# A change to a kernel

A Trainium2 kernel in raw Bass. Each change is traced through the code before it is run; then its result is given, and at the end why.

## The inputs

From the reference program:

~~~python
kernel_name = 'mk_gnn_resnorm_d2_gnn_r8_118ed0'
~~~

The reference program's inputs, by name, type and shape:

~~~text
x: float32 [6250, 256]
src: int32 [106250]
dst: int32 [106250]
edge_weight: float32 [106250]
edge_weight_n2: float32 [106250]
L0_gnn_gamma: float32 [256]
L0_gnn_beta: float32 [256]
L0_gnn_W_in: float32 [256, 256]
L0_gnn_b_in: float32 [256]
L0_gnn_W_out: float32 [256, 256]
L0_gnn_b_out: float32 [256]
L0_gnn_W_x2i: float32 [512, 512]
L0_gnn_b_x2i: float32 [512]
L0_gnn_W_h2h: float32 [256, 512]
L1_gnn_weight: float32 [256, 256]
L1_gnn_bias: float32 [256]
~~~

## The kernel

This version passes the check below. Parts that the changes do not touch are left out, as marked.

~~~python
import concourse.bass as bass
import concourse.mybir as mybir
from contextlib import ExitStack
P = 128
N, D, E = 6250, 256, 106250
NT = -(-N // P)
NTP = NT + 1
FULL = N // P
TAIL = N - FULL * P
CPG = 4
GE = CPG * P
NG = -(-(E // GE + NT) // 8) * 8
# ... lines 13 to 24 left out
FIRST = 20
GATES = 3
RING = 4
LAST_ROWS = 8
LAST_HOTS = 6
LAST_SUMS = 4
PARTS = E // GE + NT
GATHERED = NG_PLAIN
FREED = GATHERED - LAST_ROWS
UNIT_BITS = 9
FIRST_END = E // GE
EPS = 1e-5
F32 = mybir.dt.float32
BF16 = mybir.dt.bfloat16
I32 = mybir.dt.int32
ALU = mybir.AluOpType
ACT = mybir.ActivationFunctionType
AX = mybir.AxisListType
class Chain:
    def __init__(self, engine, semaphore, base=0):
        self.engine, self.semaphore, self.base, self.n = engine, semaphore, base, 0
    def __call__(self, instruction):
        instruction.then_inc(self.semaphore, 1)
        self.n += 1
        self.engine.wait_ge(self.semaphore, self.base + self.n)
def need(engine, semaphore, value):
    if not isinstance(value, int) or value > 0:
        engine.wait_ge(semaphore, value)
def is_tile(t):
    return not isinstance(t, int) or 0 <= t < NT
def over_tiles(engine, step, after=0, lag=1, turn=2):
    peeled = -(-lag // turn)
    for t in range(turn * peeled):
        step(t, t % turn)
    with engine.Fori(peeled, FULL // turn) as i:
        for s in range(turn):
            step(turn * i + s, s)
    for t in range(FULL, FULL + 1 + after):
        step(t, t % turn)
def gnn_program(nc, x, src, dst, edge_weight, edge_weight_n2, gamma, beta, w_in, b_in, w_out, b_out,
                w_x2i, b_x2i, w_h2h, w_l1, b_l1, out):
    ctx = ExitStack()
    with ctx:
        def sb(name, shape, dt=F32):
            return ctx.enter_context(nc.sbuf_tensor(name, shape, dt))
        def dram(name, shape, dt=F32):
            return nc.dram_tensor(name, shape, dt, kind="Internal").ap()
        class Semaphores(dict):
            def __missing__(self, name):
                self[name] = ctx.enter_context(nc.semaphore(name))
                return self[name]
        S = Semaphores()
        const_rows = dram("const_rows", [2, 2 * D])
        x1_table = dram("x1_table", [NT * P, D])
        group_row = dram("group_row", [NG], I32)
# ... lines 80 to 85 stand in the diff
        COLUMNS_W = 4 * D + 7 * NC
        arena = sb("arena", [P, COLUMNS_W + X_AT + 4160])
        columns, work = arena[:, 0:COLUMNS_W], arena[:, COLUMNS_W:COLUMNS_W + X_AT + 4160]
        def area(at, shape, dt=F32):
            n = 1
            for d in shape:
                n *= d
            v = work[:, at:at + n]
            if len(shape) == 2:
                v = v.rearrange("p (a b) -> p a b", b=shape[1])
            elif len(shape) == 3:
                v = v.rearrange("p (a b c) -> p a b c", b=shape[1], c=shape[2])
            return v if dt == F32 else v.bitcast(dt)
        flat_c = node_c[:, :, :].rearrange("p t d -> p (t d)")
        def part_c(k, n=1):
            return flat_c[:, k * NC:(k + n) * NC]
        win, mask, scan, rank, half_win, half_unit, upper_half, win_b = (part_c(k) for k in range(8))
        mask_i, scan_i = mask.bitcast(I32), scan.bitcast(I32)
        win_m, scan_m, rank_m, half_win_m, upper_m = (v[:, 0:NM] for v in (win, scan, rank, half_win, upper_half))
        mask_im, scan_im = mask_i[:, 0:NM], scan_i[:, 0:NM]
        kept, rest_cnt = sb("kept", [P, NX]), sb("rest_cnt", [P, NTP // 2])
        rest_code = kept[:, :]
        rec = part_c(8, 4).rearrange("p (c k) -> p c k", k=4)
        reload = part_c(8, 4).rearrange("p (h q k) -> p h q k", h=2, k=4)
        rec_put = sb("rec_put", [P, RING, 4])
        wio = columns[:, 0:4 * D].rearrange("p (k n) -> p k n", k=2)
        slot_f, src_f, place = (columns[:, 4 * D + k * NC:4 * D + (k + 1) * NC] for k in range(3))
        slot, src_id = slot_f.bitcast(I32), src_f.bitcast(I32)
        raw_si, raw_di = area(0, [NC], I32), area(NC, [NC], I32)
        raw_place = slot_f
        raw = [area(2 * NC, [NC]), half_unit, area(X_AT - 2 * NC, [NC]), area(X_AT - NC, [NC])]
        carried = columns[:, 4 * D + 3 * NC:4 * D + 7 * NC].rearrange("p (c k) -> p c k", k=RW)
        BACK_W = 2 * CPG * PARTS
        back = columns[:, 0:BACK_W].rearrange("p (c k) -> p c k", k=2)
        wx = sb("wx", [P, 4, 2 * D])
        wh = sb("wh", [P, 2, 2 * D])
        back_id = wh[:, :, :].rearrange("p k n -> p (k n)").bitcast(I32)[:, 0:2 * NU]
        w1 = sb("w1", [P, 2, D])
        gamma_b, beta_b, b1_b = sb("gamma_b", [P, D]), sb("beta_b", [P, D]), sb("b1_b", [P, D])
        place_lines = w1[:, :, :].rearrange("p k d -> p (k d)").bitcast(BF16)
        ident_lines = b1_b[:, 0:P // 2].bitcast(BF16)
        bias_b = sb("bias_b", [P, 4 * D])
        bio_b, bx_b = bias_b[:, 0:2 * D], bias_b[:, 2 * D:4 * D]
        mean_b, scale_b = sb("mean_b", [P, D]), sb("scale_b", [P, D])
        eps_c = sb("eps_c", [P, 1])
        dev = sb("dev", [P, 2])
        ident, ones, upper = sb("ident", [P, P]), sb("ones", [P, P]), sb("upper", [P, P])
        iota = sb("iota", [P, P])
        iota_w = sb("iota_w", [P, NTP])
        iota_u = flat_c[:, 12 * NC:12 * NC + NU]
# ... lines 136 to 143 left out
        free_row = tile_tabs[0:1, 0:FREED].bitcast(I32)
        basew, diag = sb("basew", [P, NTP]), sb("diag", [P, NTP])
        endcol = sb("endcol", [P, 1])
        unit_id = row_of(10, 0)
        endcol_g = sb("endcol_g", [P, 1])
        part_wins = sb("part_wins", [1, PARTS // 4], I32)
        two_dests = sb("two_dests", [1, NU // 2], I32)
        dlow, dhigh = sb("dlow", [P, 2]), sb("dhigh", [P, 2])
        dlowi, dwini = sb("dlowi", [P, 2], I32), sb("dwini", [P, 2], I32)
        wide, widest = sb("wide", [P, 2]), sb("widest", [P, 1])
        flag = sb("flag", [1, 1], I32)
        low_tab = sb("low_tab", [1, NG], I32)
        low_two = sb("low_two", [1, NG // 2], I32)
        four_wins = sb("four_wins", [1, NU // 4], I32)
        wins_f = part_c(11)[0:1, 0:NU // 4]
        parts_f = part_c(11)[0:1, 2 * P:2 * P + PARTS // 4]
        pair_row = sb("pair_row", [1, NU // 2], I32)
        zeros = sb("zeros", [P, 1, MW])
        stage = sb("stage", [P, RING, CPG], I32)
        bn6, mv, rstd = sb("bn6", [P, 2, 6]), sb("mv", [P, 4, 2]), sb("rstd", [P, 4, 1])
        mv_all, rstd_all = kept[:, 0:2 * NT].rearrange("p (t k) -> p t k", k=2), kept[:, 2 * NT:3 * NT]
        big = area(0, [RING, CPG, MW])
        hot_at = RING * CPG * MW
        hot = area(hot_at, [2, CPG, P])
        hot_b = [area(hot_at + 1024 + k * GE, [CPG, P]) for k in range(2)] + [v.rearrange("p (a b) -> p a b", b=P) for v in (bio_b, bx_b)]
        hot_w = area(hot_at + 1024, [2, CPG, P])
        hot_ahead = area(hot_at + 4928, [GE])
        tab = area(hot_at + 2048, [RING, D])
        extra = hot_at + 3584
        cx, cg, ct = (area(extra + a, [n]) for a, n in ((0, D), (D, 3 * D), (4 * D, D)))
        pair = area(hot_at + 2048, [RING, 4, MW])
        gates_in = columns[:, 8 * D:8 * D + GATES * 4 * D].rearrange("p (k n) -> p k n", k=GATES)
        ub, gb = area(2048, [2, 2 * D]), area(3072, [2, 2 * D])
        st = area(hot_at, [2, 4, P])
        node_rows = area(hot_at + 2048, [2, D])
        result = wx[:, :, :].rearrange("p k (u d) -> p (k u) d", d=D)
        xn, hn = area(hot_at + 1024, [2, D]), area(hot_at + 1536, [2, D])
        shifted = area(hot_at + 1024, [2, 2 * D])
        mean_t = area(hot_at + 2048, [2, P])
        turned = area(hot_at + 1024, [4, 2, P])
        last_hot = [hot[:, k, :, :] for k in range(2)] + [area(hot_at + 2304 + k * GE, [CPG, P]) for k in range(LAST_HOTS - 2)]
        last_rows = arena[:, BACK_W:BACK_W + LAST_ROWS * CPG * D].rearrange("p (k c) -> p k c", k=LAST_ROWS)
        assert LAST_ROWS & LAST_ROWS - 1 == 0 and BACK_W <= 4 * D + NC and BACK_W + LAST_ROWS * CPG * D <= COLUMNS_W + 2048
        assert PARTS % (4 * RING) == 0 and PARTS <= NG
        slot_row = low_tab[0:1, 0:PARTS]
        parts_i, parts_n = (area(hot_at + 4928 + k * PARTS, [PARTS])[0:1, :] for k in range(2))
        xs, xt = area(X_AT, [RING, 2 * D]), area(X_AT + 3904, [D])
        shift_t, bio_t, w_t = area(X_AT + 2048, [2, P]), area(X_AT + 2304, [4, P]), area(X_AT + 2880, [8, P])
        const_row = xs[0:1, 2:4, :]
        in_sums = node_a[:, :, :].rearrange("p t d -> p (t d)").rearrange("p (k n) -> p k n", k=2)
# ... lines 194 to 199 stand in the diff
            return hot[:, h, :, :].rearrange("p a b -> p (a b)")
        def halves(v):
            return v.rearrange("p (k n) -> p k n", k=2)
        def bank(name, n=1):
            return ctx.enter_context(nc.psum_tensor(name, [P, n * 2 * D], F32))
        banks23, banks67 = bank("ps23", 2), bank("ps67", 2)
        ps = [bank("ps0"), bank("ps1")] + [banks23[:, k * 2 * D:(k + 1) * 2 * D] for k in range(2)] + [bank("ps4"), bank("ps5")]
        ps += [banks67[:, k * 2 * D:(k + 1) * 2 * D] for k in range(2)]
        unit, picked = banks23[:, 0:NM], banks67[:, 0:NM]
        numbers_in, numbers_out = banks67[:, NM:NM + P], ps[6][:, D + P:2 * D]
        def tile_of(table, t, d=D):
            return table[:, bass.ds(t, 1), 0:d].rearrange("p o d -> p (o d)")
        def row_view(v):
            return v.rearrange("(o n) -> o n", o=1)
        edges = ((src, raw_si, "ends_loaded"), (dst, raw_di, "ends_loaded"),
                 (edge_weight, raw[2], "weight_loaded"), (edge_weight_n2, raw[3], "weight_loaded"))
        PLAIN, ALL = NG_PLAIN // RING, NG // RING
        PAIRS = NU // 2
        def pairs_of(g):
            done = [(n * PAIRS + RING * (PLAIN - FIRST) - 1) // (RING * (PLAIN - FIRST)) for n in (g - RING * FIRST, g + 1 - RING * FIRST)]
            return list(range(max(done[0], 0), min(done[1], PAIRS)))
        PACKED = NTP // 2
        LOW_BITS, WIN_BITS = 13, 6
        RANKED = 14
# ... lines 224 to 229 stand in the diff
        SUMMED = FULL // (2 * RING)
        SQUARED = SUMMED + 1 + FULL // 4
        SHIFTS = SQUARED + 5
        XPAIRS = FULL // 2
        X_SHIFT = 1 + XPAIRS // RING
        PREP = RANKED
        BATCHES = -(-NT // RING)
        TURN_LAG, WEIGH_LAG, FINAL_LAG = 2, 3, 4
        def final_sum(t):
            return ps[6 + t % 2][:, 0:D]
        def whole_by(t):
            return FIRST_END + t
        def finals_of(g, lag):
            return [t for t in range(NT) if min(whole_by(t) + lag, LAST) == g]
        def batch(b):
            return range(b * RING, min((b + 1) * RING, NT))
        message_units = messages.rearrange("(n p j) c -> n p (j c)", p=P, j=UR // P)
        def units_of(engine, q):
            v = engine.value_load(pair_row[0:1, bass.ds(q, 1)]).with_bounds(min_val=0, max_val=(NU - NT) * (1 + (1 << UNIT_BITS)))
            return [(v & ((1 << UNIT_BITS) - 1)).with_bounds(min_val=0, max_val=NU - NT),
                    (v >> UNIT_BITS).with_bounds(min_val=0, max_val=NU - NT)]
        def scales_of(g):
            return [b for b in range(BATCHES) if batch(b)[-1] in finals_of(g - 1, FINAL_LAG)]
        block = ctx.enter_context(nc.Block())
        @block.sync
        def _(sp):
            sp.wait_ge(S["pads_set"], 1)
            full2 = (E - P * GE) // GE
            even = full2 // 16 * 16
            for a, to, loaded in edges:
                v = to.rearrange("p (h q) -> p h q", h=2)
                rows = a[0:(P + full2) * GE].rearrange("(g q) -> g q", q=GE)
                sp.dma_start(v[:, 0, :], rows[0:P, :]).then_inc(S[loaded], 16)
                sp.dma_start(v[0:even, 1, :], rows[P:P + even, :]).then_inc(S[loaded], 16)
            sp.wait_ge(S["flagged"], 1)
            general = nc.sync.value_load(flag[0:1, 0:1], min_val=0, max_val=1)
            with sp.If(general):
                sp.wait_ge(S["re_empty"], 1)
                for g in range(NG // 16):
                    sp.dma_start(records[g * 16 * GE:(g + 1) * 16 * GE, :].rearrange("(p q) k -> p (q k)", p=P),
                                 rec[:, 0:16 * GE // P, :].rearrange("p q k -> p (q k)")).then_inc(S["re_cleared"], 16)
                sp.wait_ge(S["re_put"], 16 * NC)
                rv = records.rearrange("(h g q) k -> h g (q k)", h=2, q=GE)
                for hh in range(2):
                    sp.dma_start(reload[:, hh, :, :].rearrange("p q k -> p (q k)"), rv[hh]).then_inc(S["re_loaded"], 16)
            sp.wait_ge(S["lows"], 1)
            sp.dma_start(group_row.rearrange("(h g) -> g h", h=2), dlowi[:, :],
                         allow_slow_non_contiguous=True).then_inc(S["low_tabs"], 16)
            sp.wait_ge(S["low_tabs"], 16)
            sp.dma_start(low_tab[:, :], row_view(group_row)).then_inc(S["low_tabs"], 16)
            sp.wait_ge(S["low_tabs"], 32)
            def x_load(q, s):
                sp.dma_start(xs[:, s, :].rearrange("p (t d) -> p t d", t=2),
                             x[2 * q * P:(2 * q + 2) * P, :].rearrange("(t p) d -> p t d", p=P)).then_inc(S[f"xs_loaded{s}"], 16)
            sp.dma_start(xt[0:TAIL, :], x[FULL * P:N, :]).then_inc(S["xt_loaded"], 16)
            for q in range(XPAIRS):
                need(sp, S["x_used"], q - RING + 1)
                x_load(q, q % RING)
            for q in range(XPAIRS):
                need(sp, S["x_used"], XPAIRS - RING + q + 1 if q < RING else 0)
                need(sp, S["x_sq_used"], q - RING + 1)
                x_load(q, q % RING)
            sp.wait_ge(S["const_made"], 1)
            sp.dma_start(const_rows.rearrange("(o k) n -> o (k n)", o=1), const_row.rearrange("p k n -> p (k n)")).then_inc(S["const_moved"], 16)
            sp.wait_ge(S["const_moved"], 16)
            def out_loads(g, s):
                need(sp, S["out_mm"], g - RING + 1)
                r = nc.sync.value_load(low_tab[0:1, bass.ds(g, 1)]).with_bounds(min_val=0, max_val=N - P)
                sp.dma_start(tab[:, s, :], x[bass.ds(r, P), :]).then_inc(S[f"out_load{s}"], 16)
            def out_turn(i, first=False):
                for s in range(RING):
                    out_loads(RING * i + s, s)
                    if first and s == 1:
                        sp.wait_ge(S["prep_mm"], 4)
                        sp.dma_start(cx, x[0:P, :]).then_inc(S["cx_loaded"], 16)
                        sp.wait_ge(S["slots_ready"], 1)
                        sp.dma_start(in_w_row.rearrange("p (k d) -> p k d", d=D),
                                     zeros[0:1, :, 0:D].broadcast_to([1, NTP * P // D, D])).then_inc(S["row_cleared"], 16)
                    if s == (3 if first else 2) and is_tile(i):
                        sp.wait_ge(S["c_h"], i + 1)
                        sp.wait_ge(S["c_turned"], i + 1)
                        if isinstance(i, int) and i + 1 == FULL:
                            sp.dma_start(cx[0:TAIL, :], x[FULL * P:N, :]).then_inc(S["cx_loaded"], 16)
                        elif is_tile(i + 1):
                            sp.dma_start(cx, x[bass.ds((i + 1) * P, P), :]).then_inc(S["cx_loaded"], 16)
                    if s == 3 and is_tile(i):
                        sp.wait_ge(S["c_sum"], i + 1)
                        sp.dma_start(gate_rows[bass.ds(i * P, P), :], cg).then_inc(S["c_stored"], 16)
            out_turn(0, first=True)
            for i in range(1, FULL - 1):
                out_turn(i)
            for i in range(FULL - 1, PLAIN):
                out_turn(i)
            with sp.If(general):
# ... lines 324 to 329 stand in the diff
                for k in range(RING):
                    sp.wait_ge(S[f"sent{k}"], 16 * CPG * ALL)
            def back_load(q, k):
                need(sp, S["back_mm"], 2 * (q - RING + 1))
                need(sp, S["back_kept"], 2 * (q - RING + 1))
                units = units_of(nc.sync, q)
                for u in range(2):
                    sp.dma_start(pair[:, k, 2 * u:2 * u + 2, :].rearrange("p j c -> p (j c)"),
# ... lines 338 to 343 stand in the diff
            def gates_load(t, s):
                need(sp, S["gate_sums"], t - GATES + 1)
                need(sp, S["xn_made"], t - GATES + 1)
                sp.dma_start(gates_in[:, s, 0:3 * D], gate_rows[bass.ds(t * P, P), :]).then_inc(S[f"gates_load{s}"], 16)
                if isinstance(t, int) and t == FULL:
                    sp.dma_start(gates_in[0:TAIL, s, 3 * D:4 * D], x[FULL * P:N, :]).then_inc(S[f"gates_load{s}"], 16)
                else:
                    sp.dma_start(gates_in[:, s, 3 * D:4 * D], x[bass.ds(t * P, P), :]).then_inc(S[f"gates_load{s}"], 16)
            sp.wait_ge(S["w_turned"], 1)
            sp.dma_start(w1[:, :, :], w_l1.rearrange("(k p) n -> p k n", p=P)).then_inc(S["weights"], 16)
            sp.dma_start(b1_b[:, :], row_view(b_l1).broadcast_to([P, D])).then_inc(S["weights"], 16)
            sp.wait_ge(S["c_stored"], 16 * NT)
            sp.wait_ge(S["sums_done"], 1)
            sp.dma_start(const_b.rearrange("p k n -> p (k n)"),
                         const_rows.rearrange("(o k) n -> o (k n)", o=1).broadcast_to([P, 4 * D])).then_inc(S["const_moved"], 16)
            def x1_store(k, n=SPAN):
                sp.wait_ge(S["x1_made"], k * SPAN + n)
                sp.dma_start(x1_table[bass.ds(k * (SPAN * P), n * P), :].rearrange("(t p) d -> p t d", p=P),
                             node_c[:, bass.ds(k * SPAN, n), 0:D]).then_inc(S["x1_stored"], 16)
            for t in range(3 * SPAN):
                gates_load(t, t % GATES)
            with sp.Fori(3, SPANS) as i:
                for s in range(SPAN):
                    gates_load(SPAN * i + s, s % GATES)
                    if s == SPAN - 1:
                        x1_store(i - 3)
            gates_load(FULL, 0)
            for k in range(SPANS - 3, SPANS - 1):
                x1_store(k)
            x1_store(SPANS - 1, SPAN + 1)
            for g in range(GATHERED):
                sp.wait_ge(S[f"second_rows{g % LAST_ROWS}"], (g // LAST_ROWS + 1) * 16 * CPG)
                sp.sem_inc(S["second_landed"], 1)
                if 0 <= g - 3 < FREED:
                    done = nc.sync.value_load(free_row[0:1, g - 3:g - 2], min_val=1, max_val=LAST)
                    sp.wait_ge(S["second_mm"], done)
                    sp.sem_inc(S["second_freed"], 1)
            sp.wait_ge(S["result_stored0"], 16 * (BATCHES // 2 + 2))
            sp.wait_ge(S["result_stored1"], 16 * (BATCHES // 2))
        @block.gpsimd
        def _(pool):
            link = Chain(pool, S["constants"])
            nc.gpsimd.memset(ones[:, :], 1.0)
            link(nc.gpsimd.memset(ident[:, :], 0.0))
            link(nc.gpsimd.affine_select(out=ident[:, :], in_=ident[:, :], compare_op=ALU.not_equal, fill=1.0,
                                         base=0, pattern=[[-1, P]], channel_multiplier=1))
            link(nc.gpsimd.affine_select(out=upper[:, :], in_=ones[:, :], compare_op=ALU.is_gt, fill=0.0,
                                         base=0, pattern=[[1, P]], channel_multiplier=-1))
            nc.gpsimd.memset(zeros[:, :, :], 0.0)
            nc.gpsimd.memset(eps_c[:, :], EPS)
# ... lines 394 to 422 left out
            for g in range(RING * FIRST):
                if g >= RING:
                    pool.wait_ge(S["in_mm"], g - RING + 1)
# ... lines 426 to 440 left out
            for g in range(RING * FIRST, NG_PLAIN):
                if g < RING * (FIRST + 1):
                    pool.wait_ge(S[f"sent{g % RING}"], 16 * CPG * PLAIN)
                else:
                    pool.wait_ge(S["in_mm"], g - RING + 1)
# ... lines 446 to 480 left out
        def _(act):
# ... lines 482 to 495 left out
            for d, s in ((wio[:, :, 0:D], w_in.rearrange("(k p) n -> p k n", p=P)),
# ... lines 497 to 499 left out
                         (gamma_b[:, :], row_view(gamma).broadcast_to([P, D])),
                         (beta_b[:, :], row_view(beta).broadcast_to([P, D])),
                         (bio_b[:, 0:D], row_view(b_in).broadcast_to([P, D])),
                         (bio_b[:, D:2 * D], row_view(b_out).broadcast_to([P, D])),
                         (bx_b, row_view(b_x2i).broadcast_to([P, 2 * D]))):
# ... lines 505 to 528 left out
            nc.scalar.activation(ident_lines, ident[:, :], ACT.Copy)
# ... lines 530 to 560 left out
            for i in range(PREP + 5, FIRST - 1):
                scale_turn(i)
            for s in range(RING - 1):
                in_scale(FIRST - 1, s)
# ... lines 565 to 582 left out
            in_scale(FIRST - 1, RING - 1)
# ... lines 584 to 606 left out
            act.wait_ge(S["w_turned"], 1)
# ... lines 608 to 611 left out
            for g in range(RING * FIRST, NG_PLAIN):
# ... lines 613 to 704 left out
        def _(pe):
            pe.wait_ge(S["constants"], 5)
            pe.wait_ge(S["widest"], 1)
            nc.tensor.matmul(ps[6][:, 0:1], ones[:, :], widest[:, :], start=True, stop=True).then_inc(S["widest"], 1)
            def place_sums(ready, done):
                pe.wait_ge(ready, 1)
                nc.tensor.matmul(ps[6][:, 0:NTP], upper[:, :], cnt[:, :], start=True, stop=True)
                nc.tensor.matmul(ps[6][:, P:P + NTP], ones[:, :], cnt[:, :], start=True, stop=True).then_inc(done, 1)
# ... lines 713 to 717 left out
            with pe.If(general):
                for n in range(8):
                    if n:
                        pe.wait_ge(S["re_copied"], n)
                    for j in range(CPG):
                        last = nc.tensor.transpose(ps[6][:, j * P:(j + 1) * P], by_chunk(raw[n // 2])[:, n % 2, j, :], ident[:, :])
# ... lines 724 to 726 left out
                for j in range(CPG):
                    last = nc.tensor.transpose(ps[6][:, j * P:(j + 1) * P], by_chunk(raw[0])[:, 1, j, :], ident[:, :])
                last.then_inc(S["re_turned"], 1)
            pe.wait_ge(S["edges_final"], 1)
            def turn(to, v, half, turned):
                for j in range(CPG):
                    last = nc.tensor.transpose(to[:, j * P:(j + 1) * P], by_chunk(v)[:, half, j, :], ident[:, :])
# ... lines 734 to 743 left out
            def in_mm(i, s):
# ... lines 745 to 747 left out
                need(pe, S["in_added"], g - 1)
# ... lines 749 to 752 left out
                last.then_inc(S["in_mm"], 1)
            def in_turn(i, after=None):
                for s in range(RING):
                    in_mm(i, s)
                    if after:
                        after(i, s)
            def x_sum(i, s):
                pe.wait_ge(S[f"xs_loaded{s}"], 16 * i)
                nc.tensor.matmul(ps[0][:, :], ones[:, :], xs[:, s, :], start=isinstance(i, int) and i == 1 and s == 0, stop=False).then_inc(S["x_used"], 1)
            def x_square_sum(i, s):
                pe.wait_ge(S["x_sq"], RING * (i - X_SHIFT) + s - 1)
                nc.tensor.matmul(ps[1][:, :], ones[:, :], xs[:, (s - 2) % RING, :], start=isinstance(i, int) and i == X_SHIFT and s == 2,
# ... lines 765 to 768 left out
            def last_square_sums(i, s):
                if s < 2:
                    x_square_sum(i, s)
                elif s == 2:
                    pe.wait_ge(S["x_sq"], XPAIRS + 1)
                    nc.tensor.matmul(ps[1][:, 0:D], ones[0:TAIL, :], xs[0:TAIL, 0, 0:D], start=False, stop=True).then_inc(S["x_sq_used"], 1)
# ... lines 775 to 779 left out
            nc.tensor.matmul(ps[0][:, 0:D], ones[0:TAIL, :], xt[0:TAIL, :], start=False, stop=True).then_inc(S["x_sum"], 1)
            in_turn(X_SHIFT, first_square_sums)
            def tile_sums():
                pe.wait_ge(S["counted"], 2)
                nc.tensor.matmul(ps[6][0:1, 0:NU], ones[0:NT, 0:1], mask[0:NT, 0:NU], start=True, stop=True)
                nc.tensor.matmul(ps[2][0:1, 0:FREED], ones[0:NT, 0:1], mask[0:NT, NU:NU + FREED], start=True, stop=True)
                nc.tensor.matmul(ps[3][0:1, 0:PARTS], ones[0:NT, 0:1], scan[0:NT, 0:PARTS], start=True, stop=True).then_inc(S["place_sums"], 1)
# ... lines 787 to 793 left out
            def turn_affine():
                pe.wait_ge(S["x_var"], 3)
                for k in range(2):
                    nc.tensor.transpose(ps[0][:, k * P:(k + 1) * P], scale_b[:, k * P:(k + 1) * P], ident[:, :])
                for k in range(2):
                    last = nc.tensor.transpose(ps[0][:, (2 + k) * P:(3 + k) * P], mean_b[:, k * P:(k + 1) * P], ident[:, :])
                last.then_inc(S["affine_turned"], 1)
            def shift_products():
# ... lines 802 to 806 left out
                for to, c in ((ps[3], 0), (ps[0], D)):
                    for k in range(2):
                        for m in range(2):
                            last = nc.tensor.transpose(to[:, (2 * k + m) * P:(2 * k + m + 1) * P],
                                                       wio[:, k, c + m * P:c + (m + 1) * P], ident[:, :])
                last.then_inc(S["prep_mm"], 1)
            def turn_biases():
                pe.wait_ge(S["biases"], 1)
                for k in range(4):
                    last = nc.tensor.transpose(ps[1][:, k * P:(k + 1) * P], bio_b[:, k * P:(k + 1) * P], ident[:, :])
# ... lines 817 to 832 left out
            for i in range(RANKED, FIRST - 1):
# ... lines 834 to 851 left out
            def out_turn(i, tiles, first=False):
                for s in range(RING):
                    g, h = RING * i + s, s % 2
                    if not (first and s < 2):
                        out_mm(g, h)
                    if s % 2:
                        pe.wait_ge(S["w_hot"], g + 1)
                        pe.wait_ge(S["out_carried"], g + 1)
                        need(pe, S["w_added"], g - 1)
                        if s == 1 and tiles:
                            pe.wait_ge(S["c_out"], i + 1)
                        for k in range(2):
                            for j in range(CPG):
                                last = nc.tensor.matmul(ps[4][0:1, k * P:(k + 1) * P], big[:, s - 1 + k, j, D + 1:D + 2], hot_w[:, k, j, :],
                                                        start=j == 0, stop=j == CPG - 1)
                            last.then_inc(S["w_mm"], 1)
                    if s == 0 and tiles:
                        pe.wait_ge(S["cx_loaded"], (i + 1) * 16)
                        need(pe, S["c_out"], i)
                        need(pe, S["w_added"], g)
                        for k in range(2):
                            last = nc.tensor.transpose(ps[4][:, (2 + k) * P:(3 + k) * P], cx[:, k * P:(k + 1) * P], ident[:, :])
                        last.then_inc(S["c_turned"], 1)
                    if s == 1 and tiles:
                        pe.wait_ge(S["c_out"], i + 1)
                        need(pe, S["c_sum"], i)
                        for k in range(2):
                            last = nc.tensor.matmul(ps[7][:, :], ct[:, k * P:(k + 1) * P], wh[:, k, :], start=k == 0, stop=k == 1)
                        last.then_inc(S["c_mm"], 1)
                    if g + 2 < NG_PLAIN:
                        spread_places(g + 2, ps[5])
                    elif NG_PLAIN <= g < NG - 1:
                        spread_places(g + 1, ps[5])
            pe.wait_ge(S["weights_copied"], 5)
            pe.wait_ge(S["base_chain"], 3 * PACKED + 1)
            spread_places(0, ps[6])
            in_mm(FIRST - 1, 0)
            out_mm(0, 0, hot_ahead)
            spread_places(1, ps[6])
            in_mm(FIRST - 1, 1)
            in_mm(FIRST - 1, 2)
            out_mm(1, 1, hot_flat(0))
            in_mm(FIRST - 1, RING - 1)
            pe.wait_ge(S["in_added"], RING * FIRST)
            out_turn(0, True, first=True)
            for i in range(1, NT):
                out_turn(i, True)
            for i in range(NT, PLAIN):
                out_turn(i, False)
            with pe.If(general):
                spread_places(NG_PLAIN, ps[5])
                for i in range(PLAIN, ALL):
# ... lines 904 to 912 stand in the diff
                    need(pe, S["back_added"], 2 * q + u - 3)
                    for j in range(2):
                        last = nc.tensor.matmul(ps[2 * (k % 2) + u][:, 0:SUMS], hot_b[k][:, 2 * u + j, :],
                                                pair[:, k, 2 * u + j, 0:SUMS], start=j == 0, stop=j == 1)
# ... lines 917 to 925 stand in the diff
            with pe.If(general):
                with pe.Fori(PLAIN, ALL) as i:
                    in_turn(i)
            def gates_step(t, s):
                if is_tile(t):
                    pe.wait_ge(S["e_rows"], t + 1)
                    need(pe, S["e_out"], t - 1)
                    for k in range(2):
                        last = nc.tensor.transpose(ps[s % 2][:, k * P:(k + 1) * P], node_rows[:, s % 2, k * P:(k + 1) * P], ident[:, :])
                    last.then_inc(S["e_turned"], 1)
                if is_tile(t - 1):
                    r, b = 1 - s % 2, 2 + (s - 1) % 3
                    pe.wait_ge(S["e_out"], t)
                    need(pe, S["gate_sums"], t - 3)
                    for k in range(4):
                        last = nc.tensor.matmul(ps[b][:, :], st[:, r, k, :], wx[:, k, :], start=k == 0, stop=k == 3)
                    last.then_inc(S["e_mm"], 1)
            over_tiles(pe, gates_step, 1, turn=SPAN)
            def x1_sums(i, s):
                pe.wait_ge(S["x1_made"], NT)
                t = 2 * (RING * i + s)
                nc.tensor.matmul(ps[6][:, :], ones[:, :], node_c[:, t:t + 2, 0:D], start=t == 0, stop=False)
            def last_x1_sum():
                nc.tensor.matmul(ps[6][:, 0:D], ones[0:TAIL, :], node_c[0:TAIL, FULL, 0:D], start=False, stop=True).then_inc(S["x1_sum"], 1)
            def pair_sum(k, s, first=False):
                pe.wait_ge(S["x1_sq"], k + 1)
                nc.tensor.matmul(ps[7][:, :], ones[:, :], shifted[:, s, :], start=first, stop=False).then_inc(S["x1_sq_used"], 1)
            def last_pair_sum(k, s):
                pe.wait_ge(S["x1_sq"], k + 1)
                nc.tensor.matmul(ps[7][:, 0:D], ones[0:TAIL, :], shifted[0:TAIL, s, 0:D], start=False, stop=True).then_inc(S["x1_sq_used"], 1)
            def second_turn(i, after=None):
                for s in range(RING):
                    g = RING * i + s
                    h = g % LAST_HOTS
                    pe.wait_ge(S["second_hot"], g + 1)
                    rows = nc.tensor.value_load(slot_row[0:1, g:g + 1], min_val=1, max_val=GATHERED)
                    k = (rows & (LAST_ROWS - 1)).with_bounds(min_val=0, max_val=LAST_ROWS - 1)
                    pe.wait_ge(S["second_landed"], rows)
                    need(pe, S["second_added"], g - LAST_SUMS + 1)
                    for j in range(CPG):
                        last = nc.tensor.matmul(ps[g % LAST_SUMS][:, 0:D], last_hot[h][:, j, :],
                                                last_rows[:, bass.ds(k, 1), j * D:(j + 1) * D].rearrange("p o d -> p (o d)"),
                                                start=j == 0, stop=j == CPG - 1)
                    last.then_inc(S["second_mm"], 1)
                    if after:
                        after(i, s)
            for i in range(SUMMED):
                second_turn(i, x1_sums)
            last_x1_sum()
            second_turn(SUMMED)
            def pairs(i, s):
# ... lines 977 to 986 left out
            for k in range(2):
                nc.tensor.transpose(ps[6][:, k * P:(k + 1) * P], mean_b[:, k * P:(k + 1) * P], ident[:, :])
                last = nc.tensor.transpose(ps[7][:, k * P:(k + 1) * P], scale_b[:, k * P:(k + 1) * P], ident[:, :])
# ... lines 990 to 995 left out
            def turn_final(t):
# ... lines 997 to 999 left out
                for k in range(2):
                    last = nc.tensor.transpose(ps[4 + t % 2][:, k * P:(k + 1) * P], node_a[:, t, k * P:(k + 1) * P], ident[:, :])
# ... lines 1002 to 1025 left out
        def _(dve):
# ... lines 1027 to 1225 left out
            def hot_in(g, s, numbers):
                need(dve, S["in_mm"], g - 1)
# ... lines 1228 to 1234 left out
            def add_in(g, s, low):
                dve.wait_ge(S["in_mm"], g + 1)
                need(dve, S["in_added"], g)
                o = in_sums[:, :, bass.ds(low, P)]
                V.tensor_tensor(o, o, halves(ps[4 + s % 2][:, 0:D]), ALU.add).then_inc(S["in_added"], 1)
# ... lines 1240 to 1330 left out
            def tile_ends():
                link(V.tensor_tensor(diag[:, :], ends[:, :], ident[:, 0:NTP], ALU.mult))
# ... lines 1333 to 1389 left out
            for i in range(RANKED, FIRST - 1):
# ... lines 1391 to 1406 left out
            def add_weights(i, s):
# ... lines 1408 to 1410 left out
                for k in range(2):
                    need(dve, S["w_added"], g + k)
                    o = in_w_row[:, bass.ds(lows[k], P)]
# ... lines 1414 to 1448 left out
            def last_in_turn():
                left = [step for k in range((FIRST - 1 - RANKED) * BASES_T, PACKED) for step in base_steps(k)]
                assert not left
                g = RING * (FIRST - 1)
                hot_in(g, 0, numbers_in)
                lows = two_lows(FIRST - 2, 2)
# ... lines 1455 to 1459 left out
                lows = two_lows(FIRST - 1, 0)
# ... lines 1461 to 1464 left out
                lows = two_lows(FIRST - 1, 2)
                add_in(g + 2, 2, lows[0])
                out_hots(0, 1, iota[:, :], hot_flat(0))
            assert PREP + 5 == FIRST - 1
            last_in_turn()
            in_end(FIRST)
            dve.wait_ge(S["in_added"], RING * FIRST)
# ... lines 1472 to 1506 left out
            dve.sem_inc(S["w_summed"], 1)
# ... lines 1508 to 1515 left out
            def hot_back(q, k):
                dve.wait_ge(S["back_rel"], q + 1)
                need(dve, S["back_mm"], 2 * (q - RING + 1))
                V.tensor_tensor(hot_b[k], iota_ps[:, :].rearrange("p (o n) -> p o n", o=1).broadcast_to([P, CPG, P]),
                                pair[:, k, :, D + 2:D + 3].broadcast_to([P, CPG, P]), ALU.is_equal).then_inc(S["back_hot"], 1)
            def windows(n, of, table=four_wins):
                v = V.value_load(table[0:1, bass.ds(n, 1)]).with_bounds(min_val=0, max_val=1 << (4 * WIN_BITS))
                return [((v >> (WIN_BITS * u)) & ((1 << WIN_BITS) - 1)).with_bounds(min_val=0, max_val=NT) for u in of]
            def add_back(q, k, u, w):
                dve.wait_ge(S["back_mm"], 2 * q + u + 1)
                need(dve, S["back_added"], 2 * q + u)
                o = tile_of(node_c, w, SUMS)
                V.tensor_tensor(o, o, ps[2 * (k % 2) + u][:, 0:SUMS], ALU.add).then_inc(S["back_added"], 1)
            def both(g):
                before, now, after = (pairs_of(n) for n in (g - 1, g, g + 1))
                ahead = g == RING * FIRST
                if len(now) > 1 and not ahead:
                    rel_pair(now[1])
                for n in range(2):
                    if n < len(before):
                        add_pair(before[n])
                    if n == 0 and len(now) > 1 and not ahead:
                        hot_pair(now[1])
                if g % 2 == 0:
                    in_lows[:] = two_lows(g // RING, g % RING)
                add_in(g, g % RING, in_lows[g % 2])
                if after:
                    rel_pair(after[0])
                if g + 1 < NG_PLAIN:
                    hot_in(g + 1, (g + 1) % RING, iota_ps)
                if after:
                    hot_pair(after[0])
            four, in_lows = [], []
            def add_pair(q):
                if q % 2 == 0:
                    four[:] = windows(q // 2, range(4))
                for u in range(2):
                    add_back(q, q % RING, u, four[2 * (q % 2) + u])
            def hot_pair(q):
                hot_back(q, q % RING)
            tiles_i = bio_b[0:1, 0:NU].bitcast(I32)
            for u in range(4):
                last = V.tensor_scalar(tiles_i.rearrange("p (n u) -> p n u", u=4)[:, :, u], four_wins[:, :], WIN_BITS * u,
                                       (1 << WIN_BITS) - 1, ALU.logical_shift_right, ALU.bitwise_and)
            link(last)
            link(V.tensor_copy(bx_b[0:1, 0:NU], tiles_i))
            link(V.tensor_scalar(bx_b[0:1, 0:NU], bx_b[0:1, 0:NU], float(P), None, ALU.mult))
            dve.sem_inc(S["w_summed"], 1)
            hot_in(RING * FIRST, 0, iota_ps)
            dve.wait_ge(S["w_turned"], 1)
# ... lines 1566 to 1576 stand in the diff
            with dve.If(general):
                in_start(PLAIN)
                in_turn(PLAIN, first=True, numbers=iota_ps)
                with dve.Fori(PLAIN + 1, ALL - 1) as i:
                    in_turn(i, numbers=iota_ps)
                in_turn(ALL - 1, last=True, numbers=iota_ps)
                in_end(ALL)
                dve.wait_ge(S["in_added"], NG)
            dve.wait_ge(S["in_added"], NG_PLAIN)
            dve.wait_ge(S["back_added"], NU)
            dve.sem_inc(S["sums_done"], 1)
            dve.wait_ge(S["back_kept"], 2 * PAIRS)
            tiles_of = parts_i.bitcast(I32)
            for u in range(4):
                last = V.tensor_scalar(tiles_of.rearrange("p (n u) -> p n u", u=4)[:, :, u], part_wins[:, :], WIN_BITS * u,
                                       (1 << WIN_BITS) - 1, ALU.logical_shift_right, ALU.bitwise_and)
            link(last)
            link(V.tensor_copy(parts_n, tiles_of))
            for k in range(PARTS // P):
                c = slice(k * P, (k + 1) * P)
                last = V.scalar_tensor_tensor(parts_n[:, c], iota[0:1, :], float(k * P + 1), parts_n[:, c], ALU.add, ALU.subtract)
            link(last)
            link(V.tensor_copy(slot_row, parts_n))
            dve.wait_ge(S["const_moved"], 32)
            def stats(y, t, s):
                dve.wait_ge(S["e_y"], t + 1)
                need(dve, S["e_mv"], t - 1)
                dve.sem_inc(S["may"], 1)
                V.bn_stats(bn6[:, s, :], y).then_inc(S["e_bn"], 1)
            def mean_var(t, s):
                dve.wait_ge(S["e_bn"], t + 1)
                need(dve, S["mv_kept"], t - 1)
                dve.sem_inc(S["may"], 1)
                V.bn_aggr(mv[:, s, :], bn6[:, s, :]).then_inc(S["e_mv"], 1)
            def gates_step(t, s):
                r = 1 - s
                if is_tile(t - 1):
                    chain = Chain(dve, S["u_chain"], 2 * (t - 1))
                    dve.wait_ge(S["e_mm"], t)
                    need(dve, S["gates_made"], t - 2)
                    dve.sem_inc(S["may"], 1)
                    u = ps[2 + ((now[0][1] if now[0] else t) - 1) % 3][:, :]
                    chain(V.scalar_tensor_tensor(u, const_b[:, 0, :], in_w[:, bass.ds(t - 1, 1)], u, ALU.mult, ALU.add))
                    chain(V.scalar_tensor_tensor(u, const_b[:, 1, :], node_c[:, bass.ds(t - 1, 1), D], u, ALU.mult, ALU.add))
                    b = (now[0][1] - 1 if now[0] else t - 1) % GATES
                    dve.wait_ge(S[f"gates_load{b}"], gates_loads(t))
                    V.tensor_tensor(ub[:, r, :], u, gates_in[:, b, 0:2 * D], ALU.add).then_inc(S["gate_sums"], 1)
                if is_tile(t - 4):
                    stats(tile_of(node_c, t - 4), t - 4, s)
                if is_tile(t - 5):
# ... lines 1627 to 1844 left out
~~~

## The check

Each version is built for the chip and then run in the instruction-level simulator with its race detector on. The run must end, and the outputs must be finite and agree with the reference within bounds. A version can fail by a data race, a semaphore race, a deadlock, NaN or inf, wrong values, a read of memory that it has not written, or a refusal by the build. The simulator fills memory that was never written with NaN and refuses most reads of bytes that still belong to an earlier tile.

## Change 1, to the kernel above

~~~diff
--- before.py
+++ after.py
@@ -80,6 +80,7 @@
         records = dram("records", [NG * GE, 4])
         messages = dram("messages", [MROWS, MW])
         gate_rows = dram("gate_rows", [NT * P, 3 * D])
+        weight_row = dram("weight_row", [NT * P])
         node_a = sb("node_a", [P, NTP, D])
         node_c = sb("node_c", [P, NTP, MW])
         X_AT = RING * CPG * MW + 2 * NC
@@ -194,6 +195,7 @@
         low_tiles = NTP // 2
         in_w_row = flat_c[0:1, low_tiles * MW:low_tiles * MW + NTP * P]
         in_w = sb("in_w", [P, NT])
+        weight_tiles = upper[0:NT, :]
         neg_mean = in_w
         const_b = area(0, [2, 2 * D])
         def hot_flat(h):
@@ -224,6 +226,7 @@
         CLEARED = 2 * NTP // 5
         BASES_T = 5
         LAST = PARTS
+        WEIGHTS_AT = RING * (FIRST + 3)
         LAST_TURNS = LAST // RING
         LOADS_W = 9 * 16
         STATS = FULL // 2 + 1
@@ -324,6 +327,8 @@
                 with sp.Fori(PLAIN, ALL) as i:
                     for s in range(RING):
                         out_loads(RING * i + s, s)
+            sp.wait_ge(S["w_summed"], 1)
+            sp.dma_start(row_view(weight_row), in_w_row[:, 0:NT * P]).then_inc(S["row_kept"], 16)
             for k in range(RING):
                 sp.wait_ge(S[f"sent{k}"], 16 * CPG * PLAIN)
             with sp.If(general):
@@ -338,6 +343,8 @@
                                  message_units[bass.ds(units[u], 1), :, :].rearrange("o p c -> p (o c)")).then_inc(S[f"back_load{k}"], 16)
             for k in range(RING):
                 back_load(k, k)
+            sp.wait_ge(S["row_kept"], 16)
+            sp.dma_start(weight_tiles, weight_row.rearrange("(t p) -> t p", p=P)).then_inc(S["row_back"], 16)
             for i in range(1, PAIRS // RING):
                 for k in range(RING):
                     back_load(RING * i + k, k)
@@ -904,9 +911,6 @@
                     out_turn(i, False)
             pe.wait_ge(S["w_summed"], 2)
             nc.tensor.matmul(ps[6][:, 0:NU], ones[0:1, :], bx_b[0:1, 0:NU], start=True, stop=True).then_inc(S["w_turned"], 1)
-            for t in range(NT):
-                last = nc.tensor.matmul(ps[4][:, t:t + 1], in_w_row[:, t * P:(t + 1) * P], ones[0:1, 0:1], start=True, stop=True)
-            last.then_inc(S["w_turned"], 1)
             def back_mm(q, k):
                 pe.wait_ge(S["back_hot"], q + 1)
                 for u in range(2):
@@ -917,9 +921,12 @@
                     last.then_inc(S["back_mm"], 1)
             for q in pairs_of(RING * FIRST):
                 back_mm(q, q % RING)
-            pe.wait_ge(S["w_summed"], 3)
             in_mm(FIRST, 0)
             for g in range(RING * FIRST + 1, NG_PLAIN):
+                if g == WEIGHTS_AT:
+                    pe.wait_ge(S["row_back"], 16)
+                    pe.wait_ge(S["in_added"], g - 1)
+                    nc.tensor.transpose(ps[4][:, D:D + NT], weight_tiles, ident[0:NT, 0:NT]).then_inc(S["w_turned"], 1)
                 in_mm(g // RING, g % RING)
                 for q in pairs_of(g):
                     back_mm(q, q % RING)
@@ -1566,11 +1573,13 @@
             for q in pairs_of(RING * FIRST):
                 rel_pair(q)
                 hot_pair(q)
-            dve.wait_ge(S["w_turned"], 2)
-            V.tensor_copy(in_w[:, :], ps[4][:, 0:NT]).then_inc(S["w_summed"], 1)
+            dve.wait_ge(S["row_kept"], 16)
             V.memset(node_c[:, low_tiles:NTP, :], 0.0).then_inc(S["sums_zeroed"], 1)
             dve.wait_ge(S["sums_zeroed"], n + 1)
             for g in range(RING * FIRST, NG_PLAIN):
+                if g == WEIGHTS_AT:
+                    dve.wait_ge(S["w_turned"], 2)
+                    link(V.tensor_copy(in_w[:, :], ps[4][:, D:D + NT]))
                 both(g)
             for q in pairs_of(NG_PLAIN - 1):
                 add_pair(q)
~~~

### Trace

1. Diff hunks in order.
- A new DRAM row `weight_row`, [NT*P] = 49*128 = 6272 fp32.
- `weight_tiles = upper[0:NT, :]`, a [49,128] view of an existing constant.
- `WEIGHTS_AT = RING * (FIRST + 3)` = 4*23 = 92.
- SP: after `w_summed` >= 1 it stores `in_w_row[:, 0:NT*P]` to DRAM and raises `row_kept` by 16.
- SP: after the first four `back_load`s it waits `row_kept` 16, loads [49,128] into `weight_tiles` and raises `row_back` by 16.
- PE: 49 one-column matmuls into `ps[4][:, t:t+1]` go, and `wait_ge(S["w_summed"], 3)` goes. At g = 92 there is a transpose into `ps[4][:, D:D + NT]`, columns 256 to 304, raising `w_turned` to 2.
- DVE: the early copy to `in_w` goes and a `row_kept` wait precedes the memset. At g = 92 it waits `w_turned` 2 and copies `ps[4][:, D:D+NT]` into `in_w`.

2. Shapes. The store is [1,6272] to [1,6272]. The load takes row t from 128 contiguous words, [49,128]. The transpose has a 49-partition input, `ident[0:NT,0:NT]` is 49x49, and the output is [128,49] fp32, bytes 1024 to 1219 of one 2 KiB bank. Neither DMA touches PSUM. These operands are legal.

3. Is the row complete when SP stores it? SP waits `w_summed` >= 1, raised by `dve.sem_inc(S["w_summed"], 1)` after the weight additions. The lines just before it (1472 to 1506) are left out, so whether the last addition's completion is awaited there cannot be read. No failure is taken from it.

4. Is the row destroyed early? `V.memset(node_c[:, low_tiles:NTP, :], 0.0)` covers `in_w_row`, which begins at `low_tiles * MW` of the same flat area. It now follows `dve.wait_ge(S["row_kept"], 16)`. Only one DMA raises `row_kept`, and the Trainium skill's DMA page says the full 16 means that all data landed, so the source has been read. The removed PE matmuls were the other reader. This hazard is closed by that wait.

5. The DRAM round trip: SP waits `row_kept` 16 before issuing the load, so the read-after-write order comes from the semaphore and not from the queue.

6. Is `upper` still needed when it is overwritten? The printed reads are in `place_sums`, defined near the start of PE's program, each ending with an increment of `done`. The store is gated by `w_summed`, which follows the whole out phase. The PE passes `place_sums` long before the out matmuls on which DVE's weight sums depend. No printed line reads `upper` later; reads in omitted lines cannot be checked. `ident` is separate.

7. Deadlock? SP reaches the `w_summed` wait after issuing every `out_loads`, the general ones included. PE's out turns and DVE's additions need those loads, so they can finish. DVE then waits `w_turned` 1, from the matmul into `ps[6]` gated by `w_summed` 2, which DVE raises without needing SP. The first back loads, q = 0..3, need no earlier `back_mm`. DVE's `row_kept` wait needs only the store, which SP issues before its `sent` waits. At g = 92 PE waits `row_back`, which needs only SP's first four back loads, and `in_added` 91. DVE raises 91 in `both(90)`, before its own wait at 92. No cycle appears.

8. Semaphore counts. `w_turned` is raised twice, both by PE in order, so waits for 1 and 2 have one meaning. `w_summed` ends at 2 and the wait for 3 is removed. No printed wait needs a third increment.

9. What did the removed `w_summed` 3 guard? It kept `in_mm(FIRST, 0)`, which writes bank `ps[4]`, behind DVE's copy out of `ps[4]`. The early copy is gone, and earlier weight reads of `ps[4]` end before `w_summed` 2. So g = 80 needs no replacement, but the new copy at g = 92 needs the same protection.

10. Bank of the neighbours at g = 92. DVE reads sums with `halves(ps[4 + s % 2][:, 0:D])`. For g = 92, s = 0, so `in_mm(23, 0)` writes `ps[4]`. g = 91 has s = 3 and uses `ps[5]`; g = 90 has s = 2 and uses `ps[4]`.

11. Before the transpose: `pe.wait_ge(S["in_added"], g - 1)` is a wait for 91, so additions 0 to 90 are complete. The last reader of `ps[4]`, addition 90, is finished, while addition 91 reads another bank. The transpose itself has no rival in its bank. The columns 256 to 304 differ from the 0 to 255 that addition 90 reads, so this wait serves only the bank.

12. After the transpose: what holds `in_mm(92)` until DVE has copied? PE's next line is `in_mm(g // RING, g % RING)`. Its printed wait is `need(pe, S["in_added"], g - 1)`, again 91, already met. It also needs the one-hot for 92, but `both(91)` issues `hot_in(g + 1, ...)`, before DVE's loop reaches `if g == WEIGHTS_AT`. Rows for 92 depend, on Pool's side, on `in_mm` >= 89. Lines inside `in_mm` are partly omitted, but a wait on this copy would need a signal: the copy goes through `link`, and no added PE line waits for it.

13. The schedule by hand: `in_mm(91)` ends, PE transposes and raises `w_turned` to 2. DVE finishes `add_in(91)`, then `hot_in(92)`, and perhaps one `hot_pair`. PE starts the four matmuls of g = 92 into `ps[4][:, 0:D]` as soon as that hot is ready. DVE then passes `w_turned` 2 and runs `V.tensor_copy(in_w[:, :], ps[4][:, D:D + NT])`. PE writes and DVE reads one bank in all four quadrants with no order between them.

14. Do disjoint columns excuse this? The Trainium skill's PSUM page says a TensorE write against a VectorE read on the same bank and quadrant collides even at disjoint columns, and that guarding must be by bank. A `first_mm` there clears bits, not data, so the copied numbers are not erased; the fault is the simultaneous access.

15. After the copy: `add_in(92)` follows on DVE, and g = 94, the next `ps[4]` user, waits `in_added` 93, behind the copy. Only the g = 92 matmuls are exposed. `in_w` is read much later, in `gates_step`, and `link` waits for the copy.

16. Weighing: the DRAM trip, row reuse and counts hold in the printed lines. The unordered pair is `in_mm(92)` writing `ps[4]` and DVE's copy from `ps[4]`. The likely first failure is a PSUM bank conflict reported as a data race. The remaining doubt is whether the detector treats disjoint columns of one bank as a conflict.

Verdict before the run: it fails with a data race (chance of passing: 24 in 100).

### Result

The version failed with a data race.

~~~text
PsumBankConflict: PSUM bank conflict (core 0): DVE READ(ps4) and the earlier PE WRITE(ps4) both use PSUM bank 6, partitions 0-31, and nothing orders them: the earlier instruction is PE instruction #3030 and engine DVE is only synchronized with PE instructions through #3022.
Prior Instruction I-37214 :  PE Matmult out=[dt.float32@ps4_set+128:[[512, 128], [1, 128]]] in=[dt.float32@arena_set+12736:[[18560, 128], [1, 128]], dt.float32@arena_set+9100:[[18560, 128], [1, 128]]] start_tensor_calc=False stop_tensor_calc=True tile_size=(128, 128) tile_position=(0, 0)  update:S[in_mm]++1
Current Instruction I-59186 : DVE TensorCopy wait:S[w_turned]>=2 out=[dt.float32@in_w_set:[[49, 128], [1, 49]]] in=[dt.float32@ps4_set+256:[[512, 128], [1, 49]]]  update:S[dve_chain]++1
~~~

## Trying a fix

Steps 12 and 13 found this. PE #3030, writing `ps4+128`, fits the last matmul of `in_mm(23, 0)`; the DVE `TensorCopy` reads `ps4+256`, synchronized only through #3022, likely the transpose. PE needs a signal after the copy; restoring the third `w_summed` supplies it.

~~~diff
--- before.py
+++ after.py
@@ -928,4 +928,5 @@
                     pe.wait_ge(S["in_added"], g - 1)
                     nc.tensor.transpose(ps[4][:, D:D + NT], weight_tiles, ident[0:NT, 0:NT]).then_inc(S["w_turned"], 1)
+                    pe.wait_ge(S["w_summed"], 3)
                 in_mm(g // RING, g % RING)
                 for q in pairs_of(g):
@@ -1581,4 +1582,5 @@
                     dve.wait_ge(S["w_turned"], 2)
                     link(V.tensor_copy(in_w[:, :], ps[4][:, D:D + NT]))
+                    dve.sem_inc(S["w_summed"], 1)
                 both(g)
             for q in pairs_of(NG_PLAIN - 1):
~~~

`link` waits for the copy before `dve.sem_inc` raises `w_summed` to 3, so `in_mm(23, 0)` starts after the read. The new wait should close no cycle: `both(91)` needs only `in_mm` 92 and back products that PE issued before the transpose. All three increments come from DVE in order. What remains is a later read of `upper` or `in_w` in a left-out line, which the first stop could have hidden; a pass is likely. Chance of passing: 85 in 100.

The patched version passed the check.

The pass confirms that ordering `in_mm(23, 0)` behind the linked copy removes the conflict; it was not run on a chip. The patch cures the fault. It gives up PE running that group during the copy. The forecast's "`both(91)` needs only `in_mm` 92 and back products" is too narrow: `hot_back` also waits `back_rel`, and `rel_pair` and most of `hot_in` are left out.

## Why change 1 failed

Steps 12 to 14 give the pair and the rule: PSUM is guarded by bank and quadrant, not by column. Before the change, PE's `wait_ge(S["w_summed"], 3)` ahead of `in_mm(FIRST, 0)` put the next writer behind the copy.

A chip would be harmed if the two overlap: the Trainium skill's PSUM page has such a pair raise `PSUM_COLLISION` and return wrong read data, disjoint columns included.

The trace in hindsight. The forecast was right, and by the true cause. Step 12 decided it, finding that no wait of PE between the transpose's signal and the matmuls of `in_mm(92)` depends on the copy; steps 13 and 14 gave the order and the bank rule.

Step 13 says "the four matmuls of g = 92". The message shows one writing just 128 columns at offset 128, so four cannot fill 256 columns over four chunks; the count is likely eight, matching #3022 to #3030. Step 7's "needs only SP's first four back loads" is too narrow: SP also passes its `sent` waits and its `row_kept` wait before it issues the load that raises `row_back`.

The result settles step 16's doubt: disjoint columns of one bank do conflict. Steps 3, 6, 9 and 12 leaned on left-out lines; the message agrees with step 12, and the pass of the patched version shows no fault in the others.

To carry over. When a result is parked in unused columns of a PSUM bank that another group also uses, check that the consumer's read is ordered against any other engine's next access to that bank in the same quadrants, such as the next matmul, not only after the matmul that produced the result.
